# A change to a kernel

A Trainium2 kernel in raw Bass. Each change is traced through the code before it is run; then its result is given, and at the end why.

## The inputs

The reference program's inputs, by name, type and shape:

~~~text
L0_attn_x: float32 [4, 512, 512]
L0_attn_Wq: float32 [512, 512]
L0_attn_bq: float32 [512]
L0_attn_Wk: float32 [512, 512]
L0_attn_bk: float32 [512]
L0_attn_Wv: float32 [512, 512]
L0_attn_bv: float32 [512]
L0_attn_Wo: float32 [512, 512]
L0_attn_bo: float32 [512]
L0_ffn_gate_cp: float32 [8134]
L0_ffn_up_cp: float32 [8134]
L0_ffn_down_cp: float32 [8134]
~~~

## The kernel

This version passes the check below. Parts that the changes do not touch are left out, as marked.

~~~python
import math
from contextlib import ExitStack
import numpy as np
import concourse.bass as bass
from concourse import mybir
F32 = mybir.dt.float32
F32R = mybir.dt.float32r
F16 = mybir.dt.float16
BF16 = mybir.dt.bfloat16
U8 = mybir.dt.uint8
U32 = mybir.dt.uint32
ALU = mybir.AluOpType
ACT = mybir.ActivationFunctionType
AX_X = mybir.AxisListType.X
P = 128
B, S, D = 4, 512, 512
H, HD = 16, 32
INTER = 2048
# ... lines 19 to 25 left out
NG = INTER // P
# ... lines 27 to 32 left out
CHUNKS = 1 + NG // 4
# ... lines 34 to 55 left out
def tile_rows():
    t, seg = grid()
    phase = (t - seg).reshape(INTER, D)[:, 0]
    order = np.argsort(-phase, kind="stable").reshape(NG, P)
# ... lines 60 to 78 left out
def weight_plan():
    t, seg = grid()
    delta = (N_CTRL - 1.0) / (INTER * D - 1)
    factor = np.zeros((CHUNKS, P, 4, 512), np.float32)
    index = np.zeros((CHUNKS, P, 4, 512), np.int64)
    tap = np.arange(-1, 3)[:, None]
    block = np.arange(D)[None, :] * INTER + np.arange(NG)[:, None] * P
    for e in range(2):
        for n in range(NG):
            s = seg[block[n]] + e
            poly = blend_shifted(t[block[n] + P // 2] - s, SCALE * delta)
            for d in range(4):
                row = e * ZR + 4 * n + d
                factor[0, row] = poly[:, d]
                index[0, row] = s[None] + tap
    t2, seg2, rows = t.reshape(INTER, D), seg.reshape(INTER, D), tile_rows()
    for g in range(NG):
        of, cols = 1 + g // 4, slice(g % 4 * P, (g % 4 + 1) * P)
        first = seg2[rows[g], 0]
        for p, (lo, hi) in enumerate(pieces(g)):
# ... lines 99 to 105 left out
            for d in range(4):
                factor[of, 4 * p + d, :, cols] = poly[:, d]
                index[of, 4 * p + d, :, cols] = s[None] + tap
        for r, h in enumerate(windows(g)):
            if h < D:
                s = seg2[rows[g], h]
                factor[of, MOM + r, :, cols] = blend(t2[rows[g], h] - s)
                index[of, MOM + r, :, cols] = s[None] + tap
    factor[1:, ZR:] = factor[1:, :ZR]
    index[1:, ZR:] = index[1:, :ZR]
    return factor, np.clip(index, 0, N_CTRL - 1)
def moment_plan():
    basis = np.zeros((3, D, P))
    for g in range(NG):
# ... lines 120 to 125 left out
BM_PAIRS = [(m, c) for m, chunks in enumerate(((0, 1, 2), (1, 2, 3), (3,))) for c in chunks]
BM_COLS = len(BM_PAIRS) * 2 * P
BD_COLS = NG * 2 * P
def shape_constants():
    t, seg = grid()
    rows = tile_rows()
    factor, _ = weight_plan()
    basis = moment_plan()
    assert all((m, c) in BM_PAIRS or not basis[m, c].any() for m in range(3) for c in range(KC))
    bm = np.stack([np.stack(in_two(basis[m, c])) for m, c in BM_PAIRS])
    u = (rows % P - P // 2) / SCALE
    bd = np.zeros((NG, 2, 2, NG, 4, P), np.float32)
    mask = np.zeros((P, NG, 512), np.uint8)
    for g in range(NG):
# ... lines 140 to 150 left out
    moments = bm.transpose(2, 0, 1, 3).reshape(P, BM_COLS)
    pieces_of = bd.reshape(NG, 2, P, P).transpose(2, 0, 1, 3).reshape(P, BD_COLS)
    zeros = np.zeros((P, 2 * B * (XT_ROWS - D) * S // P), np.float32)
    return {"c_basis": factor, "c_phase": np.concatenate([moments, pieces_of, zeros], axis=1),
# ... lines 155 to 163 left out
def aligned(nc):
    return -(-nc.sbuf_base // 32) * 32
# ... lines 166 to 171 left out
def build_kernel(nc, x, wq, wk, wv, wo, bq, bk, bv, bo, cpts, c_factor, c_bases, c_mask, c_dist, c_ident, c_scale,
                 out):
    bases_d = nc.dram_tensor("bases_scratch", (P, BM_COLS + BD_COLS), F32, kind="Internal").ap()
    moment_d = bases_d[:, 0:BM_COLS]
# ... lines 176 to 178 left out
    mom_d = nc.dram_tensor("moment_scratch", (B * 2, NG, MOM, S), F32, kind="Internal").ap()
# ... lines 180 to 182 left out
    with ExitStack() as outer:
        def sems(ctx, *names):
            return [ctx.enter_context(nc.semaphore(n)) for n in names]
        psum = [outer.enter_context(nc.psum_tensor(f"bank{i}", [P, 512], F32)) for i in range(8)]
        w_at = aligned(nc)
        w_room = outer.enter_context(nc.sbuf_tensor("w_room", [P, 2, 4, KC, D], F32R))
        KB = 1024
        factor = {0: nc.alloc_sbuf_tensor_at("factor0", [P, 4, 512], F32, offset=w_at),
                  1: nc.alloc_sbuf_tensor_at("factor1", [P, 4, 512], F32, offset=w_at + 32 * KB),
                  2: nc.alloc_sbuf_tensor_at("factor2", [P, 4, 512], F32, offset=w_at + 48 * KB)}
        taps = {0: nc.alloc_sbuf_tensor_at("taps0", [P, 4, 512], F32, offset=w_at + 8 * KB),
                1: nc.alloc_sbuf_tensor_at("taps1", [P, 4, 512], F32, offset=w_at + 40 * KB),
                2: nc.alloc_sbuf_tensor_at("taps2", [P, 4, 512], F32, offset=w_at + 24 * KB)}
        bm_early = nc.alloc_sbuf_tensor_at("bm_early", [P, len(BM_PAIRS), 2, P], F32R, offset=w_at + 16 * KB)
        xt_room = outer.enter_context(nc.sbuf_tensor("xt_room", [P, 2, KC, S], F32R))
        v_room = outer.enter_context(nc.sbuf_tensor("v_room", [P, QT, D], F32))
        mask = v_room[:].rearrange("p a n -> p (a n)").bitcast(U8).rearrange("p (g n) -> p g n", g=NG)
# ... lines 200 to 203 left out
        made = sems(outer, *[f"made{c}" for c in range(CHUNKS)])
        chunk_ld = sems(outer, *[f"chunk_ld{c}" for c in range(CHUNKS)])
        stored = (res_st, xt_st)
        def load_early(act):
            act.dma_start(mask.bitcast(U32).rearrange("p g n -> p (g n)"), c_mask).then_inc(mask_ld, 16)
            for c in range(2):
                act.dma_start(factor[c][:], c_factor[c]).then_inc(chunk_ld[c], 16)
                act.dma_start(taps[c][:], cpts[c]).then_inc(chunk_ld[c], 16)
            act.wait_ge(bases_st, 16)
            act.dma_start(bm_early[:].bitcast(F32).rearrange("p k e n -> p (k e n)"), moment_d).then_inc(bme_ld, 16)
            act.dma_start(factor[2][:], c_factor[2]).then_inc(chunk_ld[2], 16)
# ... lines 215 to 218 left out
        def taps_op(eng, c, n):
            if n == 0:
                eng.wait_ge(chunk_ld[c], 32)
            if n < 4:
                eng.tensor_tensor(taps[c][:, n, :], taps[c][:, n, :], factor[c][:, n, :], ALU.mult
                                  ).then_inc(made[c], 1)
                return
            a, b, done = ((0, 1, 2), (2, 3, 4), (0, 2, 6))[n - 4]
            eng.wait_ge(made[c], done)
            eng.tensor_tensor(taps[c][:, a, :], taps[c][:, a, :], taps[c][:, b, :], ALU.add).then_inc(made[c], 1)
        attention(nc, sems, psum, w_room, v_room, xt_room, stored, load_early, lay_out,
                  (wq, wk, wv, wo), bq, bk, bv, c_dist, c_ident, c_scale, x_t, xt_d, mid_d,
                  taps_op, bm_early, bme_ld, moment_sems, mom_sv, mom_d)
        ffn(nc, sems, psum, w_room, v_room, xt_room, w_at, stored, mask, factor, taps, bm_early,
            (pad_st, mask_ld, made, chunk_ld, moment_sems, mom_sv), taps_op, cpts, c_factor, moment_d, piece_d, xt_d, mom_d, mid_d, bo, out_t)
# ... lines 234 to 247 left out
def steps_keys(steps, before=True):
    return [key for s in steps for key in UNITS.get(s, []) + TURNS.get(s, []) if before or place(key, s) == 0]
# ... lines 250 to 277 left out
def active(table, s, carry):
    return [key for key in table.get(s, []) if carry or place(key, s) == 0]
def attention(nc, sems, psum, w_room, v_room, xt_room, stored, load_early, lay_out, weights, bq, bk, bv,
              c_dist, c_ident, c_scale, x_t, xt_d, mid_d, taps_op, bm_early, bme_ld, moment_sems, mom_sv, mom_d):
    with ExitStack() as ctx:
# ... lines 283 to 545 left out
        def _(dve):
            def norm_stats(b, tiles):
# ... lines 548 to 551 left out
                dve.nop(nofuse=True)
# ... lines 553 to 588 left out
            def bias_and_max(b, s, tiles):
# ... lines 590 to 595 left out
                for i in tiles:
# ... lines 597 to 601 left out
                    dve.nop(nofuse=True)
# ... lines 603 to 631 left out
            def step(b, s, carry, carried):
# ... lines 633 to 670 left out
                for half, t in SPLITS.get(s, []):
# ... lines 672 to 720 left out
            for s in range(HALF, H + AV_LAG):
# ... lines 722 to 725 left out
                if s == H + 2:
                    moment_low(2)
                    for n in range(4):
                        taps_op(dve, 0, n)
            ctx_low(B - 1, KC - 1)
            for n in range(4, 7):
                taps_op(dve, 0, n)
            for q in range(QT):
                add_residual(B - 1, q)
                for n in range(2 * q, min(2 * q + 2, 7)):
                    taps_op(dve, 1, n)
        @block.scalar
        def _(act):
# ... lines 739 to 795 left out
            def step(b, s, carry):
# ... lines 797 to 810 left out
                for half, t in SPLITS.get((s + 1) % H, []) if s < H else []:
# ... lines 812 to 924 left out
        def _(sp):
            def load_x(b, t):
                sp.dma_start(x_in[:, t, :], rows_of(x_t, QT * b + t)).then_inc(x_ld[t], 16)
            def store_xt(b):
                bank, used = pj_use(("x", QT - 1), b)
                sp.wait_ge(pj_free[bank], used + 1)
                sp.nop(nofuse=True)
# ... lines 932 to 934 left out
            def stack(b, c, half):
                for m in range(2):
                    sp.wait_ge(ql_ready, 8 * b + 2 * c + m + 1)
                    sp.nop(nofuse=True)
                for h in (2 * half, 2 * half + 1):
                    n = HPC * c + h
                    if later(b) or n >= RING:
                        sp.wait_ge(st_full, ST_UNITS * H * b + ST_UNITS * (n - RING + 1))
                        sp.nop(nofuse=True)
# ... lines 944 to 950 left out
            def load_max(b, s):
                sp.wait_ge(max_read, H * b + s + 1)
                sp.nop(nofuse=True)
# ... lines 954 to 957 left out
            def store_sum(b, q):
                bank, used = pj_use(("o", q), b)
                sp.wait_ge(pj_free[bank], used + 1)
                sp.nop(nofuse=True)
# ... lines 962 to 980 left out
            sp.nop(nofuse=True)
# ... lines 982 to 985 left out
                load_piece(n)
            stack(0, 0, 0)
            stack(0, 0, 1)
            store_xt(0)
            load_max(0, 0)
            for s in range(1, HALF):
                if s in (2, 3, 6, 7):
                    stack(0, (s + 2) // 4, s % 2)
                load_max(0, s)
            with sp.Fori(1, B) as b:
                for t in range(QT):
                    load_x(b, t)
                load_max(b - 1, 8)
                load_max(b - 1, 9)
                stack(b - 1, 3, 0)
                load_max(b - 1, 10)
                stack(b - 1, 3, 1)
                for q in range(QT):
                    sp.wait_ge(pj_full, pj_total(("x", q), b))
                    sp.nop(nofuse=True)
                    load_residual(b - 1, q)
                load_max(b - 1, 11)
                store_xt(b)
                load_max(b - 1, 12)
                load_max(b - 1, 13)
                stack(b, 0, 0)
                load_max(b - 1, 14)
                stack(b, 0, 1)
                load_max(b - 1, 15)
                load_max(b, 0)
                load_max(b, 1)
                stack(b, 1, 0)
                load_max(b, 2)
                stack(b, 1, 1)
                load_max(b, 3)
                load_max(b, 4)
                load_max(b, 5)
                stack(b, 2, 0)
                store_sum(b - 1, 0)
                load_max(b, 6)
                stack(b, 2, 1)
                store_sum(b - 1, 1)
                store_sum(b - 1, 2)
                store_sum(b - 1, 3)
                load_max(b, 7)
                for q in range(QT):
                    sp.wait_ge(res_st[q], 16 * b)
                sp.nop(nofuse=True)
            for q in range(QT):
                load_residual(B - 1, q)
            load_max(B - 1, 8)
            load_max(B - 1, 9)
            stack(B - 1, 3, 0)
            load_max(B - 1, 10)
            stack(B - 1, 3, 1)
            for s in range(11, H):
                load_max(B - 1, s)
            for m in range(3):
                sp.wait_ge(mom_lo, m + 1)
                sp.nop(nofuse=True)
                per = 8 if m < 2 else 4
                for e in range(2):
                    sp.dma_start(mom_d[2 * (B - 1) + e, :, 8 * m:8 * m + per, :],
                                 parts[0:NG * per, m % 2, m // 2, e, :].bitcast(F32)).then_inc(mom_sv[m % 2], 16)
            for q in range(QT):
                store_sum(B - 1, q)
BATCHES = [B - 1, *range(B - 1)]
STEPS = B * NG
LAG = 2
def ffn_order():
    order = [("gen", 0, 0, 1), ("gen", 1, 0, 1)]
    turn = 0
    for k in range(STEPS):
        t, g = divmod(k, NG)
        if t == 0:
            order.append(("gu", k, 0, 0))
        else:
            order.append(("gu", k, 0, turn % 2))
            turn += 1
        if k >= LAG:
# ... lines 1066 to 1079 stand in the diff
    pair = ORDER[at][3]
    return next((item for item in ORDER[at - 1::-1] if item[3] == pair), None) if at else None
def pair_of(kind, n, half=0):
    return next(p for what, m, h, p in ORDER if (what, m, h) == (kind, n, half))
def ffn(nc, sems, psum, w_room, v_room, xt_room, w_at, stored, mask, factor, taps, bm_early, early, taps_op, cpts, c_factor,
        moment_d, piece_d, xt_d, mom_d, mid_d, bo, out_t):
    pad_st, mask_ld, made, chunk_ld, (mom_full, mom_hi, mom_lo), mom_sv = early
    KB = 1024
    with ExitStack() as ctx:
        sb = lambda n, s, dt: ctx.enter_context(nc.sbuf_tensor(n, s, dt))
        def alias(name, shape, dt, at):
            return nc.alloc_sbuf_tensor_at(name, shape, dt, offset=at)
        silu = sb("silu", [P, 2, S], F32)
        inner = sb("inner", [P, 2, S], F32)
# ... lines 1094 to 1100 stand in the diff
        coef_at = aligned(nc)
        coef = sb("coef", [P, 2, 512], F32R)
        bo_all = alias("bo_all", [P, D], F32, coef_at)
        w_new = sb("w_new", [P, 2, 512], F32)
        in_hi = sb("in_hi", [P, 2, S], F32R)
        in_lo = sb("in_lo", [P, 2, S], F32R)
# ... lines 1107 to 1115 stand in the diff
        sum_bank = psum[4:8]
        res_st, xt_st = stored
        made_hi = sems(ctx, *[f"made_hi{c}" for c in range(CHUNKS)])
        made_lo = sems(ctx, *[f"made_lo{c}" for c in range(CHUNKS)])
        dup_ld = sems(ctx, *[f"dup_ld{c}" for c in range(CHUNKS)])
        bd_ld = sems(ctx, "bd_ld0", "bd_ld1")
        z_ld = sems(ctx, *[f"z_ld{g}" for g in range(NG)])
        zm_ld = sems(ctx, *[f"zm_ld{q}" for q in range(4)])
        mid_ld = sems(ctx, *[f"mid_ld{q}" for q in range(QT)])
        out_st = sems(ctx, *[f"out_st{q}" for q in range(QT)])
        (bm_ld, xt_ld, bo_ld, bo_added, gen_full, start_read, w_merged, wh_ready, wl_ready,
         gate_full, up_full, silu_ready, inner_ready, ih_ready, il_ready, down_done, tile_full, sum_ready) = sems(
            ctx, "bm_ld", "xt_ld", "bo_ld", "bo_added", "gen_full", "start_read",
            "w_merged", "wh_ready", "wl_ready", "gate_full", "up_full", "silu_ready", "inner_ready", "ih_ready",
            "il_ready", "down_done", "tile_full", "sum_ready")
        block = ctx.enter_context(nc.Block())
        def after_down(eng, k):
            t, g = divmod(k, NG)
            if g == NG - 1:
                eng.wait_ge(tile_full, QT * (t + 1))
            else:
                eng.wait_ge(down_done, (NG - 1) * t + g + 1)
        def tiles_of(room, m, c):
            return room[m * ZR:(m + 1) * ZR, m, 4 * (c - 1):4 * c, :].rearrange("p g n -> p (g n)")
        def taps_low(eng, c, m):
            eng.wait_ge(made_hi[c], 2)
            rows = slice(m * ZR, (m + 1) * ZR)
            if c == 0:
                hi, lo = coef[rows, m, :], in_lo[rows, 0, :]
            else:
                hi, lo = tiles_of(wgu_hi, m, c), tiles_of(wgu_lo, m, c)
            eng.tensor_tensor(lo, taps[c][rows, 0, :], hi.bitcast(F32), ALU.subtract).then_inc(made_lo[c], 1)
        def copy_across(eng, c):
            eng.wait_ge(made_lo[c], 2)
            eng.nop(nofuse=True)
            for m in range(2):
                own, other = slice(m * ZR, (m + 1) * ZR), slice((1 - m) * ZR, (2 - m) * ZR)
                if c == 0:
                    eng.dma_start(coef[other, m, :].bitcast(F32), in_lo[own, 0, :].bitcast(F32)
                                 ).then_inc(dup_ld[0], 16)
                    continue
                for room in (wgu_hi, wgu_lo):
                    tiles = room[:, m, 4 * (c - 1):4 * c, :].rearrange("p g n -> p (g n)")
                    eng.dma_start(tiles[other].bitcast(F32), tiles[own].bitcast(F32)).then_inc(dup_ld[c], 16)
        @block.tensor
        def _(pe):
            def room_for(at):
                before = used_before(at)
                if before is None:
                    return
                kind, n, half, _ = before
                if kind == "gu":
                    pe.wait_ge(inner_ready, n + 1)
                elif kind == "gen":
                    pe.wait_ge(w_merged, n + 1)
                else:
                    pe.wait_ge(mom_lo, 3 * n + 2 + half)
            def moments(t, half, pair):
                if half == 0:
                    if t == 1:
                        pe.wait_ge(bm_ld, 16)
                    pe.wait_ge(xt_ld, 32 * t)
                for i, m in enumerate(MOM_TILES[half]):
                    some = [(n, c) for n, (of, c) in enumerate(BM_PAIRS) if of == m]
                    for n, c in some:
                        first, last = n == some[0][0], n == some[-1][0]
                        pe.matmul(pair[i][:, :], bm[:, n, 0, :], xt_room[:, 0, c, :], start=first, stop=False)
                        pe.matmul(pair[i][:, :], bm[:, n, 0, :], xt_room[:, 1, c, :], start=False, stop=False)
                        mm = pe.matmul(pair[i][:, :], bm[:, n, 1, :], xt_room[:, 0, c, :], start=False, stop=last)
                    mm.then_inc(mom_full, 1)
            def make_down(g, pair):
                if g == 0:
                    pe.wait_ge(dup_ld[0], 32)
                if g % 4 == 0:
                    pe.wait_ge(bd_ld[g // 4 % 2], 16 * (g // 8 + 1))
                for e in range(2):
                    hi, lo = bd[:, g // 4 % 2, g % 4, 0, :], bd[:, g // 4 % 2, g % 4, 1, :]
                    pe.matmul(pair[e][:, :], hi, coef[:, e, :], start=True, stop=False)
                    mm = pe.matmul(pair[e][:, :], lo, coef[:, e, :], start=False, stop=True)
                mm.then_inc(gen_full, 1)
            def gate_up(k, pair):
                t, g = divmod(k, NG)
                if t == 0 and g % 4 == 0:
                    pe.wait_ge(dup_ld[1 + g // 4], 64)
                if g % 4 == 0:
                    pe.wait_ge(zm_ld[g // 4], 32 * (t + 1))
                pe.wait_ge(z_ld[g], 32 * (t + 1))
                for m, full in ((0, gate_full), (1, up_full)):
                    pe.matmul(pair[m][:, :], wgu_hi[:, m, g, :], z[:, g, :], start=True, stop=False)
                    pe.matmul(pair[m][:, :], wgu_lo[:, m, g, :], z[:, g, :], start=False, stop=True).then_inc(full, 1)
            def down(k):
                t, g = divmod(k, NG)
                pe.wait_ge(il_ready, k + 1)
                if t == 0:
                    pe.wait_ge(wl_ready, g + 1)
                for i in range(QT):
                    if g == 0 and t:
                        pe.wait_ge(sum_ready, QT * (t - 1) + i + 1)
                    rows = slice(i * P, (i + 1) * P)
                    hi, lo = in_hi[:, k % 2, rows], in_lo[:, k % 2, rows]
                    pe.matmul(sum_bank[i][:, :], hi, wd_hi[:, g, :], start=(g == 0), stop=False)
                    pe.matmul(sum_bank[i][:, :], hi, wd_lo[:, g, :], start=False, stop=False)
                    mm = pe.matmul(sum_bank[i][:, :], lo, wd_hi[:, g, :], start=False, stop=(g == NG - 1))
                    if g == NG - 1:
                        mm.then_inc(tile_full, 1)
                if g < NG - 1:
                    mm.then_inc(down_done, 1)
            for at, (kind, n, half, p) in enumerate(ORDER):
                if kind == "down":
                    down(n)
                    continue
                room_for(at)
                if kind == "mom":
                    moments(n, half, pairs[p])
                elif kind == "gen":
                    make_down(n, pairs[p])
                else:
                    gate_up(n, pairs[p])
        @block.scalar
        def _(act):
            def moment_high(t, half):
                pair = pairs[pair_of("mom", t, half)]
                for i, m in enumerate(MOM_TILES[half]):
                    n = 3 * t + m
                    act.wait_ge(mom_full, n + 1)
                    if n >= 2:
                        act.wait_ge(mom_sv[n % 2], 32 * (n // 2))
                    act.copy(mom_st[:, n % 2, 0, :], pair[i][:, :]).then_inc(mom_hi, 1)
            def taps_high(c):
                act.wait_ge(made[c], 7)
                for m in range(2):
                    rows = slice(m * ZR, (m + 1) * ZR)
                    hi = coef[rows, m, :] if c == 0 else tiles_of(wgu_hi, m, c)
                    act.copy(hi, taps[c][rows, 0, :]).then_inc(made_hi[c], 1)
            def down_start(g):
                act.wait_ge(gen_full, g + 1)
                if g >= 2:
                    act.wait_ge(wl_ready, g - 1)
                act.copy(w_new[:, g % 2, :], pairs[1][0][:, :]).then_inc(start_read, 1)
            def down_high(g):
                act.wait_ge(w_merged, g + 1)
                if g == 0:
                    act.wait_ge(made_lo[0], 2)
# ... lines 1259 to 1264 stand in the diff
                if k >= 2:
                    act.wait_ge(inner_ready, k - 1)
                act.activation(silu[:, k % 2, :], pairs[pair_of("gu", k)][0][:, :], ACT.Silu).then_inc(silu_ready, 1)
            def inner_high(k):
                act.wait_ge(inner_ready, k + 1)
                if k >= 2:
                    after_down(act, k - 2)
                act.copy(in_hi[:, k % 2, :], inner[:, k % 2, :]).then_inc(ih_ready, 1)
            taps_high(0)
            for n in range(2):
                act.wait_ge(mom_sv[n], 32 * (2 - n))
            taps_high(1)
            copy_across(act, 0)
            copy_across(act, 1)
            for g in range(2):
                down_start(g)
                down_high(g)
            for kind, n, half, _ in ORDER[2:]:
# ... lines 1283 to 1290 stand in the diff
                elif kind == "mom":
                    moment_high(n, half)
        @block.vector
        def _(dve):
            def moment_low(t, half):
                pair = pairs[pair_of("mom", t, half)]
                for i, m in enumerate(MOM_TILES[half]):
                    n = 3 * t + m
                    dve.wait_ge(mom_hi, n + 1)
                    dve.tensor_tensor(mom_st[:, n % 2, 1, :], pair[i][:, :], mom_st[:, n % 2, 0, :].bitcast(F32),
                                      ALU.subtract).then_inc(mom_lo, 1)
            def merge(g):
                if g == 0:
                    dve.wait_ge(mask_ld, 16)
                    dve.nop(nofuse=True)
                dve.wait_ge(start_read, g + 1)
                dve.nop(nofuse=True)
                dve.copy_predicated(w_new[:, g % 2, :], mask[:, g, :], pairs[1][1][:, :]).then_inc(w_merged, 1)
            def down_low(g):
                dve.wait_ge(wh_ready, g + 1)
                dve.tensor_tensor(wd_lo[:, g, :], w_new[:, g % 2, :], wd_hi[:, g, :].bitcast(F32), ALU.subtract
                                  ).then_inc(wl_ready, 1)
            def multiply(k):
                dve.wait_ge(silu_ready, k + 1)
                dve.wait_ge(up_full, k + 1)
                if k >= 2:
                    dve.wait_ge(il_ready, k - 1)
                dve.tensor_tensor(inner[:, k % 2, :], pairs[pair_of("gu", k)][1][:, :], silu[:, k % 2, :], ALU.mult
                                  ).then_inc(inner_ready, 1)
            def add_down(t):
                for i in range(QT):
                    dve.wait_ge(tile_full, QT * t + i + 1)
                    dve.wait_ge(bo_added, QT * t + i + 1)
                    dve.tensor_tensor(resid[:, i, :], sum_bank[i][:, :], resid[:, i, :], ALU.add
                                      ).then_inc(sum_ready, 1)
            for c in range(2):
                for m in range(2):
                    taps_low(dve, c, m)
            for g in range(2):
                merge(g)
                down_low(g)
# ... lines 1332 to 1343 stand in the diff
                    merge(n)
                    down_low(n)
                elif kind == "mom":
                    moment_low(n, half)
            add_down(B - 1)
        @block.gpsimd
        def _(pool):
            def inner_low(k):
                pool.wait_ge(ih_ready, k + 1)
                if k == 0:
                    pool.wait_ge(dup_ld[0], 32)
                pool.tensor_tensor(in_lo[:, k % 2, :], inner[:, k % 2, :], in_hi[:, k % 2, :].bitcast(F32),
                                   ALU.subtract).then_inc(il_ready, 1)
            def add_bias(t):
                if t == 0:
                    pool.wait_ge(bo_ld, 16)
                for i in range(QT):
                    pool.wait_ge(mid_ld[i], 16 * (t + 1))
                    pool.tensor_tensor(resid[:, i, :], resid[:, i, :], bo_all[:], ALU.add).then_inc(bo_added, 1)
# ... lines 1363 to 1370 stand in the diff
        def _(sp):
            def load_chunk(c):
                sp.dma_start(factor[c][:], c_factor[c]).then_inc(chunk_ld[c], 16)
                sp.dma_start(taps[c][:], cpts[c]).then_inc(chunk_ld[c], 16)
            def load_pieces(q):
                if q >= 2:
                    sp.wait_ge(gen_full, 4 * (q - 1))
                    sp.nop(nofuse=True)
                cols = slice(q * 4 * 2 * P, (q + 1) * 4 * 2 * P)
                sp.dma_start(bd[:, q % 2].bitcast(F32).rearrange("p g e n -> p (g e n)"), piece_d[:, cols]
                             ).then_inc(bd_ld[q % 2], 16)
            def load_windows(t, g):
                b = BATCHES[t]
                if t:
                    sp.wait_ge(up_full, NG * (t - 1) + g + 1)
                    sp.nop(nofuse=True)
                for e in range(2):
                    rows = bass.AP(xt_d.tensor, ((2 * b + e) * XT_ROWS + 8 * g) * S,
                                   [[S, WIN], [WIN_STEP * S, 4], [1, S]])
                    at = e * ZR + MOM
                    sp.dma_start(z[at:at + 4 * WIN, g, :].bitcast(F32), rows
                                 ).then_inc(z_ld[g], 16)
            def store_moment(t, m):
                n, b = 3 * t + m, BATCHES[t]
                sp.wait_ge(mom_lo, n + 1)
                sp.nop(nofuse=True)
                per = 8 if m < 2 else 4
                for e in range(2):
                    sp.dma_start(mom_d[2 * b + e, :, 8 * m:8 * m + per, :],
                                 mom_st[0:NG * per, n % 2, e, :].bitcast(F32)
                                 ).then_inc(mom_sv[n % 2], 16)
            def load_moments(t, q):
                b = BATCHES[t]
                if q == 0:
                    n = 3 * t + 2
                    sp.wait_ge(mom_sv[n % 2], 32 * (n // 2 + 1))
                    sp.wait_ge(mom_sv[(n - 1) % 2], 32 * ((n - 1) // 2 + 1))
                    sp.nop(nofuse=True)
                for e in range(2):
                    sp.dma_start(z[e * ZR:e * ZR + MOM, 4 * q:4 * q + 4, :].bitcast(F32),
                                 mom_d[2 * b + e, 4 * q:4 * q + 4].rearrange("g r n -> r g n")
                                 ).then_inc(zm_ld[q], 16)
            def load_xt(t):
                b = BATCHES[t]
                sp.wait_ge(mom_full, 3 * t)
                sp.nop(nofuse=True)
                for e in range(2):
                    sp.dma_start(xt_room[:, e].bitcast(F32),
                                 xt_d[2 * b + e, 0:D].rearrange("(c p) n -> p c n", p=P)).then_inc(xt_ld, 16)
            def load_mid(t):
                for i in range(QT):
                    if t:
                        sp.wait_ge(out_st[i], 16 * t)
                        sp.nop(nofuse=True)
                    sp.dma_start(resid[:, i, :], mid_d[QT * BATCHES[t] + i]).then_inc(mid_ld[i], 16)
            def store_out(t):
                for i in range(QT):
                    sp.wait_ge(sum_ready, QT * t + i + 1)
                    sp.nop(nofuse=True)
                    sp.dma_start(out_t[QT * BATCHES[t] + i], resid[:, i, :]).then_inc(out_st[i], 16)
            load_pieces(0)
            load_moments(0, 0)
            sp.wait_ge(xt_st, 32 * B)
            sp.wait_ge(pad_st, 16)
            for q in range(QT):
                sp.wait_ge(res_st[q], 16 * B)
# ... lines 1437 to 1464 stand in the diff
                    load_mid(t - 1)
                for m in range(3):
                    store_moment(t, m)
                if t == 1:
                    sp.wait_ge(gen_full, NG)
                    sp.nop(nofuse=True)
                    sp.dma_start(bo_all[:], bo.partition_broadcast(P)).then_inc(bo_ld, 16)
                if t < B - 1:
                    load_xt(t + 1)
                for g in range(NG):
                    load_windows(t, g)
                    if g % 4 == 3:
                        load_moments(t, g // 4)
            store_out(B - 2)
            load_mid(B - 1)
            store_out(B - 1)
            for q in range(QT):
                sp.wait_ge(out_st[q], 16 * B)
_INS = ["x", "Wq", "Wk", "Wv", "Wo", "bq", "bk", "bv", "bo"]
def kernel(**inputs):
    import concourse.bacc as _bacc
    from concourse.bass_utils import run_bass_kernel_spmd as _run
    nc = _bacc.Bacc("TRN2", target_bir_lowering=False, num_devices=1)
    arrays = {n: np.ascontiguousarray(inputs[f"L0_attn_{n}"]) for n in _INS}
    for n in ("Wq", "Wk", "bq", "bk"):
        w = arrays[n]
        arrays[n] = np.ascontiguousarray(w.reshape(-1, KC, HPC, HD).swapaxes(2, 3).reshape(w.shape))
    for n in ("bq", "bk"):
        arrays[n] = np.ascontiguousarray(arrays[n].reshape(KC, P).T)
    arrays["windows"] = control_windows([np.asarray(inputs[f"L0_ffn_{n}_cp"]) for n in ("gate", "up", "down")])
    arrays.update(shape_constants())
    order = [*_INS, "windows", "c_basis", "c_phase", "c_mask", "c_dist", "c_ident", "c_scale"]
    args = [nc.dram_tensor(n, arrays[n].shape, mybir.dt.from_np(arrays[n].dtype), kind="ExternalInput").ap()
            for n in order]
    result = nc.dram_tensor("result", (B, S, D), F32, kind="ExternalOutput").ap()
    build_kernel(nc, *args, result)
    r = _run(nc, [arrays], core_ids=[0])
    return r.results[0]["result"]
~~~

## The check

Each version is built for the chip and then run in the instruction-level simulator with its race detector on. The run must end, and the outputs must be finite and agree with the reference within bounds. A version can fail by a data race, a semaphore race, a deadlock, NaN or inf, wrong values, a read of memory that it has not written, or a refusal by the build. The simulator fills memory that was never written with NaN and refuses most reads of bytes that still belong to an earlier tile.

## Change 1, to the kernel above

~~~diff
--- before.py
+++ after.py
@@ -1066,14 +1066,18 @@
             order.append(("down", k - LAG, 0, None))
         if t == 0 and g + 2 < NG:
             order.append(("gen", g + 2, 0, 1))
-        if t < B - 1 and g in ((8, 9) if t == 0 else (6, 8)):
-            half = 0 if g == (8 if t == 0 else 6) else 1
+        if t < B - 1 and g in ((11, 13) if t == 0 else (6, 8)):
+            half = 0 if g == (11 if t == 0 else 6) else 1
             if t == 0:
                 order.append(("mom", 1, half, 1))
             else:
                 order.append(("mom", t + 1, half, turn % 2))
                 turn += 1
     return order + [("down", k, 0, None) for k in range(STEPS - LAG, STEPS)]
+TAPS = {0: [(2, i) for i in range(4)], 1: [(2, i) for i in range(4, 7)], 2: [(2, 7), (3, 0)], 3: [(3, 1), (3, 2)],
+        4: [(3, 3), (3, 4)], 5: [(3, 5), (3, 6)], 6: [(3, 7), (4, 0)], 7: [(4, 1), (4, 2)], 8: [(4, 3), (4, 4), (4, 5)],
+        9: [(4, 6)], 10: [(4, 7)]}
+HIGHS = {1: 2, 5: 3, 9: 4}
 ORDER = ffn_order()
 MOM_TILES = ((0, 1), (2,))
 def used_before(at):
@@ -1094,7 +1098,6 @@
         mom_st = sb("mom_st", [P, 2, 2, S], F32R)
         wgu_hi = sb("wgu_hi", [P, 2, NG, P], F32R)
         wgu_lo = sb("wgu_lo", [P, 2, NG, P], F32R)
-        z_at = aligned(nc)
         z = sb("z", [P, NG, S], F32R)
         bm = sb("bm", [P, len(BM_PAIRS), 2, P], F32R)
         bd = sb("bd", [P, 2, 4, 2, P], F32R)
@@ -1107,9 +1110,9 @@
         resid_at = aligned(nc)
         resid = sb("resid", [P, QT, D], F32)
         factor[3] = alias("factor3", [P, 4, 512], F32, resid_at)
-        factor[4] = alias("factor4", [P, 4, 512], F32, z_at + 16 * KB)
+        factor[4] = alias("factor4", [P, 4, 512], F32, resid_at)
         taps[3] = alias("taps3", [P, 4, 512], F32, w_at + 56 * KB)
-        taps[4] = alias("taps4", [P, 4, 512], F32, z_at + 24 * KB)
+        taps[4] = alias("taps4", [P, 4, 512], F32, w_at + 24 * KB)
         wd_hi = w_room[:, 0].rearrange("p a c n -> p (a c) n")
         wd_lo = w_room[:, 1].rearrange("p a c n -> p (a c) n")
         pairs = (psum[0:2], psum[2:4])
@@ -1259,6 +1262,8 @@
                     act.wait_ge(made_lo[1], 2)
                 if g == 8:
                     act.wait_ge(made_lo[2], 2)
+                if g == 12:
+                    act.wait_ge(made_lo[4], 2)
                 act.copy(wd_hi[:, g, :], w_new[:, g % 2, :]).then_inc(wh_ready, 1)
             def gated(k):
                 act.wait_ge(gate_full, k + 1)
@@ -1283,8 +1288,8 @@
                 if kind == "gu":
                     gated(n)
                     inner_high(n)
-                    if n in (1, 3, 4):
-                        taps_high((2, 3, 4)[n // 2])
+                    if n in HIGHS:
+                        taps_high(HIGHS[n])
                 elif kind == "gen":
                     down_start(n)
                     down_high(n)
@@ -1332,12 +1337,12 @@
             for kind, n, half, _ in ORDER[2:]:
                 if kind == "gu":
                     multiply(n)
-                    if n < 4:
-                        for i in range(*((0, 4), (4, 7))[n % 2]):
-                            taps_op(dve, 2 + n // 2, i)
-                    if n in (2, 4, 5):
-                        taps_low(dve, (2, 3, 4)[n // 2 + n % 2 - 1], 0)
-                        taps_low(dve, (2, 3, 4)[n // 2 + n % 2 - 1], 1)
+                    for c, i in TAPS.get(n, []):
+                        if i < 7:
+                            taps_op(dve, c, i)
+                        else:
+                            taps_low(dve, c, 0)
+                            taps_low(dve, c, 1)
                     if n % NG == LAG - 1 and n >= NG:
                         add_down(n // NG - 1)
                 elif kind == "gen":
@@ -1363,8 +1368,6 @@
             for k in range(STEPS):
                 t, g = divmod(k, NG)
                 inner_low(k)
-                for n in range(2 * k, min(2 * k + 2, 7)):
-                    taps_op(pool, 4, n)
                 if g == NG - 1:
                     add_bias(t)
         @block.sync
@@ -1437,28 +1440,31 @@
             for g in range(4):
                 load_windows(0, g)
             sp.dma_start(taps[2][:], cpts[2]).then_inc(chunk_ld[2], 16)
-            load_chunk(4)
             load_pieces(1)
-            load_chunk(3)
-            sp.dma_start(bm[:].bitcast(F32).rearrange("p k e n -> p (k e n)"), moment_d).then_inc(bm_ld, 16)
-            copy_across(sp, 2)
-            load_xt(1)
             for g in range(4, 8):
                 load_windows(0, g)
             load_moments(0, 1)
+            load_chunk(3)
+            copy_across(sp, 2)
+            sp.dma_start(taps[4][:], cpts[4]).then_inc(chunk_ld[4], 16)
+            for g in range(8, 12):
+                load_windows(0, g)
+            load_moments(0, 2)
             load_pieces(2)
             sp.wait_ge(made[3], 4)
             sp.nop(nofuse=True)
+            sp.dma_start(factor[4][:], c_factor[4]).then_inc(chunk_ld[4], 16)
+            copy_across(sp, 3)
+            for g in range(12, NG):
+                load_windows(0, g)
+            load_moments(0, 3)
+            sp.dma_start(bm[:].bitcast(F32).rearrange("p k e n -> p (k e n)"), moment_d).then_inc(bm_ld, 16)
+            load_xt(1)
+            sp.wait_ge(made[4], 4)
+            sp.nop(nofuse=True)
             load_mid(0)
-            copy_across(sp, 3)
-            sp.wait_ge(made_lo[4], 2)
-            sp.nop(nofuse=True)
-            for g in range(8, 16):
-                load_windows(0, g)
-                if g % 4 == 0:
-                    load_moments(0, g // 4)
+            load_pieces(3)
             copy_across(sp, 4)
-            load_pieces(3)
             for t in range(1, B):
                 if t > 1:
                     store_out(t - 2)
~~~

### Trace

1. The diff, hunk by hunk.
   - `ffn_order`: `mom` 1 halves move from k = 8, 9 to k = 11, 13, on pair 1 (PSUM banks 2, 3).
   - New tables `TAPS` and `HIGHS`, keyed by the `gu` number.
   - `z_at` goes. `factor[4]` moves to `resid_at` (shared with `factor[3]`), and `taps[4]` to `w_at + 24 KB` (shared with `taps[2]`).
   - `down_high`: at g == 12 a wait on `made_lo[4]` ≥ 2.
   - ACT: `taps_high` 2, 3, 4 after gu 1, 5, 9.
   - DVE: chunks 2, 3 and 4 run from `TAPS`.
   - Pool: its `taps_op` calls on chunk 4 are removed.
   - SP: the loads of z windows, moments, chunks 3 and 4, bm, xt, mid and pieces are reordered.

2. Memory map. `w_room` is 2·4·4·512·4 = 64 KiB per partition. `wd_hi[g]` is at 2g KiB, `wd_lo[g]` at 32 + 2g KiB. `taps[2]` and the new `taps[4]` cover 24–32 KiB, that is `wd_hi[12..15]`. `taps[3]` at 56–64 KiB is `wd_lo[12..15]`, and `factor[2]` at 48–56 KiB is `wd_lo[8..11]`. `bm_early` is 7·2·128·4 = 7168 bytes at 16 KiB and ends below 24 KiB. `resid` is 4·512·4 = 8 KiB, exactly one factor. No allocation grows, and `z_at` had no use beyond the two replaced aliases.

3. Does the DMA into `taps[4]` overwrite live `taps[2]`? It follows `copy_across(sp, 2)` on SP, which opens with `eng.wait_ge(made_lo[c], 2)` and a nop. Both `made_lo[2]` increments come from `taps_low`, which waits `made_hi[c]` ≥ 2; ACT's copies wait `made[c]` ≥ 7. All seven ops, both high copies and both low subtractions are finished. The source DMA had landed too, as op 0 waits `chunk_ld[2]` ≥ 32. Closed.

4. Does `factor[4]` overwrite live `factor[3]`? SP runs `sp.wait_ge(made[3], 4)` before it. The four multiplications are the only readers of factor 3. Op 4 is issued after op 3 on DVE, and the queue is strict FIFO, so the first four increments belong to them. Each reads after `chunk_ld[3]` ≥ 32. Then `load_mid(0)` writes `resid` behind `sp.wait_ge(made[4], 4)`, the same argument for chunk 4. Pool no longer touches either. Closed.

5. Does `wd_hi[12]` overwrite live `taps[4]`? ACT's `down_high(12)` waits `made_lo[4]` ≥ 2, which follows every reader. `wd_lo[12]` over `taps[3]` is written by DVE at gen 12 (k = 10). DVE's `taps_low(3)` is at k = 6 and had waited for ACT's reads through `made_hi[3]`; moreover `wh_ready` ≥ 13 follows ACT's wait on `made_lo[4]`, later in DVE order. `wd_lo[8]` over `factor[2]` at gen 8 keeps `made_lo[2]`. Gens 0 to 7 stay in ranges of chunks 0 and 1, whose `made_lo` waits precede them.

6. DVE against ACT: can they wait in a ring?
   - k = 1: DVE does multiply(1), ops 4–6 of chunk 2, merge(3). ACT does `inner_high(1)`, `taps_high(2)` (needs `made[2]` = 7), `down_start(3)`. DVE's merge waits `start_read` 4, given after that. No ring.
   - k = 2: `taps_low(2)` needs ACT's copies after gu 1. Then (3, 0) needs chunk 3.
   - k = 5: ops 5 and 6 make `made[3]` = 7, and ACT copies after gu 5. k = 6: (3, 7), then (4, 0).
   - k = 9: (4, 6) makes 7, and ACT copies. k = 10: (4, 7) precedes merge(12), so ACT's new wait at g == 12 is met by an op already ahead of merge(12).
   
   Keys are global step numbers, so nothing repeats at k ≥ 16. Every index of chunks 2 to 4 from 0 to 7 occurs once. The `done` counts are 2, 4, 6 at ops 4, 5, 6, each already incremented by earlier ops.

7. SP's long chain: can a DMA needed by PE stand behind a wait that needs that PE work?
   - Before `copy_across(2)`: windows 0–7, moments 0 and 1, pieces 0 and 1, chunk 3. `made_lo[2]` comes at k = 2, needing gens up to 3, z 0–2 and dup 1 (issued by ACT). Available.
   - `load_pieces(2)` waits `gen_full` ≥ 4; gen 3 is in k = 1.
   - `made[3]` ≥ 4 comes at k = 4: gu 4 needs `dup_ld[2]` ≥ 64, windows 4 and moments 1, all issued earlier. Gen 4 onwards uses pieces 1.
   - `copy_across(3)` waits `made_lo[3]`, reached at k = 6. This needs only pieces 1, since gen 8 follows multiply(6). `factor[4]` for (4, 0) is issued before this wait, and `taps[4]` earlier.
   - Gu 8 needs dup 3 (four DMAs of 16 = 64), windows 8 and moments 2: all issued.
   - `made[4]` ≥ 4 comes at k = 8, from (4, 3). PE needs nothing behind SP's wait.
   - `load_pieces(3)` waits `gen_full` ≥ 8, met at k = 5. It stands before `copy_across(4)`, whose `made_lo[4]` comes at k = 10; gen 12 wants `bd_ld[1]` ≥ 32 and gets it. Gu 12 wants `dup_ld[4]` 64 and windows 12: issued.
   
   No ring.

8. The moved moments. At k = 11 the order is gu 11, down 9, gen 13, mom (1, 0). `room_for` gives `w_merged` ≥ 14. bm and xt for t = 1 were issued with `load_xt(1)` waiting only `mom_full` ≥ 3. Gen 14 then waits `mom_lo` ≥ 5 (tiles 3 and 4). At k = 13, gen 15 then mom (1, 1), waiting `w_merged` ≥ 16. Gu 17 on pair 1 waits `mom_lo` ≥ 6. PE, ACT and DVE walk the same `ORDER`, so banks 2 and 3 change hands only through these semaphores. `moment_low` waits `mom_hi`, so ACT and DVE do not read the same bank together.

9. `mom_st` slots. n = 3 waits `mom_sv[1]` ≥ 32 and n = 4 waits `mom_sv[0]` ≥ 64, both from attention. n = 5 waits `mom_sv[1]` ≥ 64, needing SP's `store_moment(1, 0)`. SP reaches it after `copy_across(4)`, which needs only k = 10, and then `mom_lo` ≥ 4, given at k = 11. The ring question closes, since n = 5 comes at k = 13.

10. `bo_all` over `coef` waits `gen_full` ≥ 16. SP first passes `store_moment(1, 2)`, `mom_lo` ≥ 6, which follows gen 15 in `ORDER`, with no further SP input: windows 12–15 and dup 4 are out. Pool's `add_bias(0)` then gets `bo_ld` and `mid_ld`.

11. Is z wholly written before gate_up, now that chunk 4 is not staged there? Each g has one `load_windows(0, g)` (4 + 4 + 4 + 4) and each quarter one `load_moments(0, q)`. Their rows start at `e * ZR + MOM` and `e * ZR`, as in later trips. `z_ld` and `zm_ld` reach 32, and no tile is loaded twice in t = 0. Semaphore totals for `chunk_ld[4]` stay 2·16. Those two DMAs share one semaphore, and the only wait is for the full 32, which the Trainium skill's page on DMA treats as all data landed.

12. Weighed together: no access lacks an ordering and no wait lacks its producer. The riskiest new accesses are `taps[4]` over `taps[2]`, closed by the `made_lo[2]` wait inside `copy_across(sp, 2)`, and `wd_hi[12]` over `taps[4]`, closed by `act.wait_ge(made_lo[4], 2)`. The new SP order leaves some slack at each wait. The forecast is a pass; what doubt remains lies in the parts of attention left out.

Verdict before the run: it passes the check (chance of passing: 90 in 100).

### Result

The version passed the check. It also gave the right result on a Trainium2 chip.

## Why change 1 passed

A near version deadlocked:

~~~text
DeadlockException: Deadlock detected!
simulate(): machine quiescent with 13 timeline(s) still parked — deadlock:
  Core 0: SP waits for DVE, DVE waits for ACT, ACT waits for SP.
  The program has branches, so an instruction said to be still to come may never run.
  Core 0: SP is stuck at I-7989 (EventSemaphore, just before kernel.py:1162): made_lo4 (Sem192) is 0 and must be >= 2. DVE I-7443 (TensorTensor, kernel.py:1150) would add 1, but comes 3 instructions after I-7437, where DVE is stuck; 1 more instruction would add to it.
[cut]
~~~

From that version to this one:

~~~diff
--- before.py
+++ after.py
@@ -1067,6 +1067,6 @@
         if t == 0 and g + 2 < NG:
             order.append(("gen", g + 2, 0, 1))
-        if t < B - 1 and g in ((8, 9) if t == 0 else (6, 8)):
-            half = 0 if g == (8 if t == 0 else 6) else 1
+        if t < B - 1 and g in ((11, 13) if t == 0 else (6, 8)):
+            half = 0 if g == (11 if t == 0 else 6) else 1
             if t == 0:
                 order.append(("mom", 1, half, 1))
@@ -1464,6 +1464,6 @@
             sp.nop(nofuse=True)
             load_mid(0)
+            load_pieces(3)
             copy_across(sp, 4)
-            load_pieces(3)
             for t in range(1, B):
                 if t > 1:
~~~

The place that could most easily break is SP's `copy_across(sp, 4)`. It opens with `eng.wait_ge(made_lo[c], 2)`, and DVE now gives those two increments at k = 10, from `10: [(4, 7)]`. Behind it on SP stands `store_moment(1, 0)`.

ACT's `moment_high` for n = 5 needs that store: `act.wait_ge(mom_sv[n % 2], 32 * (n // 2))` is `mom_sv[1]` ≥ 64, while attention gives only 32 there. The line `if t < B - 1 and g in ((11, 13) if t == 0 else (6, 8)):` puts n = 5 at k = 13. SP is then past the copy, and `mom_lo` ≥ 4 comes from k = 11.

The near version had `(8, 9)`, so n = 5 fell at k = 9. ACT waited for SP's store. DVE waited for ACT, likely on `mom_hi` ≥ 6, ahead of `taps_low` of chunk 4. SP waited for `made_lo4`, at 0. That is the message's ring: SP, DVE, ACT, SP.

The rule comes from the code: each engine's stream passes its waits in order. In the kernel before the change, `(8, 9)` was safe because `taps_low` of chunk 4 ran at k = 5.

Moving `load_pieces(3)` ahead of the copy is likely not decisive: gen 12 is the first that needs it, and DVE does `taps_low` of chunk 4 before `merge(12)`. That move alone was not run.

The trace in hindsight. Step 9 decided it: it found that n = 5 needs `mom_sv[1]` ≥ 64 from a store behind `copy_across(4)`, and closed it with k = 13 after k = 10. The near version's message confirms that ring. 

Step 12 named `taps[4]` over `taps[2]` and `wd_hi[12]` over `taps[4]` as riskiest and did not list the moment turn, the place where the near version failed. Step 5's claim on chunks 0 and 1 can be read in print: the diff's line 1259, the `made_lo[1]` wait, directly follows the `made_lo[0]` wait under `if g == 0:`. Step 12's doubt about the parts of attention left out is settled for this check, and the chip run gave the right result.

To carry over. When work on one engine is delayed and another engine's in-order stream waits for it, list what stands behind that wait, here the moment stores, and check that every consumer of those comes later in the shared order than the delayed work.
